# A change to a kernel

A Trainium2 kernel in raw Bass. Each change is traced through the code before it is run; then its result is given, and at the end why.

## The inputs

The reference program's inputs, by name, type and shape:

~~~text
x: float32 [4, 512, 256]
ctx_1024: float32 [4, 512, 256]
fside_BxSxS2_0: float32 [4, 512, 512]
mask_BxSxS2_ik1: int32 [4, 512, 512]
L0_attn_a_param: float32 [256]
L0_attn_w_in: float32 [8, 32, 32]
L0_attn_w_a: float32 [8, 32, 32]
L0_xattn_in_proj_w: float32 [768, 256]
L0_xattn_in_proj_b: float32 [768]
L0_xattn_out_w: float32 [256, 256]
L0_xattn_out_b: float32 [256]
L0_ffn_W_fc: float32 [1024, 256]
L0_ffn_b_fc: float32 [1024]
L0_ffn_A_fc: float32 [16, 256]
L0_ffn_B_fc: float32 [1024, 16]
L0_ffn_W_proj: float32 [256, 1024]
L0_ffn_b_proj: float32 [256]
L0_ffn_A_proj: float32 [16, 1024]
L0_ffn_B_proj: float32 [256, 16]
L1_attn_in_proj_weight: float32 [768, 256]
L1_attn_in_proj_bias: float32 [768]
L1_attn_out_proj_weight: float32 [256, 256]
L1_attn_out_proj_bias: float32 [256]
L1_xattn_wq_k: float32 [256, 256]
L1_xattn_wq_b: float32 [256]
L1_xattn_wk_k: float32 [256, 256]
L1_xattn_wk_b: float32 [256]
L1_xattn_wv_k: float32 [256, 256]
L1_xattn_wv_b: float32 [256]
L1_xattn_wo_k: float32 [256, 256]
L1_xattn_wo_b: float32 [256]
L1_ffn_g1: float32 [256]
L1_ffn_Wq: float32 [256, 256]
L1_ffn_Wdkv: float32 [256, 128]
L1_ffn_Wuk: float32 [128, 256]
L1_ffn_Wuv: float32 [128, 256]
L1_ffn_Wo: float32 [256, 256]
L1_ffn_g2: float32 [256]
L1_ffn_gate_w: float32 [256, 8]
L1_ffn_w1: float32 [8, 256, 512]
L1_ffn_w2: float32 [8, 512, 256]
~~~

## The kernel

This version passes the check below. Parts that the changes do not touch are left out, as marked.

~~~python
import concourse.bass as bass
from concourse import mybir
from contextlib import ExitStack
F32 = mybir.dt.float32
BF16 = mybir.dt.bfloat16
I32 = mybir.dt.int32
ALU = mybir.AluOpType
ACT = mybir.ActivationFunctionType
AX = mybir.AxisListType
P = 128
NB, S, D = 4, 512, 256
H, HD = 16, 16
NT = S // P
NC = D // P
G, J = 4, 4
F = 1024
NF = F // P
R = 16
LAT = 128
NE, EH = 8, 512
NH = EH // P
BANK = 512
QSCALE = 0.25
LN_EPS, RMS_EPS = 1e-5, 1e-6
LORA_SCALING = 2.0
QMAX = 127.0
ROUND = 1.5 * 2.0 ** 23
NEG = -998244352.0
LOWEST = -3.0e38
RMAX = bass.bass_isa.ReduceOp.max
Q_PARTS = (0, 0, 1, 1, 0, 2)
K_PARTS = (0, 1, 0, 1, 2, 0)
ROWS = len(Q_PARTS) * HD
Q_SLOPE = ROWS
K_SLOPE = ROWS + 3
ALL_ROWS = ROWS + 9
CLAMPED = {h: (0 if h < 7 else 1 if h < 9 else 2, 3 if h % 2 == 0 else 2) for h in range(11)}
CLAMP_AT = {}
# ... lines 39 to 42 left out
CLAMP_COLS = _at
PACK = [
    ("gates", 2 * NC * P), ("a_param", NC),
    ("l0_q", NC * D), ("l0_k", NC * D), ("l0_v", NC * D), ("l0_o", G * D),
    ("l0_qb", NC), ("l0_kb", NC), ("l0_vb", D), ("l0_ob", D),
    ("fc", NC * F), ("fc_b", NF), ("proj", NF * D), ("proj_b", D),
    ("l1_q", NC * D), ("l1_k", NC * D), ("l1_v", NC * D), ("l1_o", G * D),
    ("l1_qb", NC), ("l1_kb", NC), ("l1_vb", D), ("l1_ob", D),
    ("x_q", NC * D), ("x_k", NC * D), ("x_v", NC * D), ("x_o", G * D),
    ("x_qb", NC), ("x_kb", NC), ("x_vb", D), ("x_ob", D),
    ("m_q", NC * D), ("m_lat", NC * LAT), ("m_k", D), ("m_v", D), ("m_o", G * D),
    ("g1", D), ("g2", D), ("router", NC * NE), ("ident", P), ("before", NE * NE),
]
PACK_AT, _at = {}, 0
# ... lines 57 to 59 left out
PACK_COLS = _at
CONST = {"ident": 0, "tri_q": P, "tri_k": 2 * P}
CONST_COLS = 3 * P
WINDOW, ALIBI, MASKED, CAUSAL = range(4)
STEPS = {WINDOW: 1, ALIBI: NT, MASKED: NT, CAUSAL: NT}
KINDS = (WINDOW, ALIBI, MASKED, CAUSAL)
QUADS_BEFORE = {WINDOW: 0, ALIBI: G, MASKED: G * 5, CAUSAL: G * 9}
QUADS = G * 13
def corrections(h, q):
    first, n = CLAMPED.get(h, (NT, 0))
    return [(d, CLAMP_AT[h] + m * (S - first * P) + (d - first) * P) for d in range(first, q + 1) for m in range(n)]
# ... lines 71 to 90 left out
class Events:
    def __init__(self, ctx, nc, name, per_turn, once=0):
        self.sem = ctx.enter_context(nc.semaphore(name))
        self.per_turn, self.once, self.name = per_turn, once, name
    def at(self, turn, count):
        return turn * self.per_turn + (self.once + count)
class Steps:
    def __init__(self, counted):
        self.counted, self.count, self.turn = counted, 0, None
    def one(self):
        self.count += 1
        return 1
    def so_far(self):
        return self.count if self.turn is None else self.counted.at(self.turn, self.count)
    def begin(self, turn):
        assert self.count == self.counted.once, (self.counted.name, "once", self.count)
        self.count, self.turn = 0, turn
    def end(self):
        assert self.count == self.counted.per_turn, (self.counted.name, "per turn", self.count)
VECTOR_ONCE, VECTOR_TURN = 25, 185
ACT_ONCE, ACT_TURN = 3, 1
def decoder(nc, ins, out):
    ctx = ExitStack()
    with ctx:
        def sb(name, shape, dt=F32):
            return ctx.enter_context(nc.sbuf_tensor(name, shape, dt))
        def events(name, per_turn, once=0):
            return Events(ctx, nc, name, per_turn, once)
# ... lines 119 to 130 left out
        side = sb("side", [P, max(CLAMP_COLS // 2, 2 * NT * S + NT * S // 2)])
        w1 = sb("w1", [P, 2, NC, EH])
        w2 = sb("w2", [P, 2, NH, D])
        mx = sb("mx", [P, G, NT, J])
        mr = sb("mr", [P, NT, J])
        mp = sb("mp", [P, G, NT, 3, J], BF16)
        mrow = sb("mrow", [3 * J, S], BF16)
        stats = sb("stats", [P, NT, 6])
        mv = sb("mv", [P, NT, 2])
        ve = sb("ve", [P, NT])
        rstd = sb("rstd", [P, NT])
        half = sb("half", [P, NT])
        small = sb("small", [P, 24])
        logit = sb("logit", [P, 4, NT * NE])
        spare = sb("spare", [P, 88])
        comb = sb("comb", [P, NT, NE])
        gat = sb("gat", [P, 3, NT])
        ps = ctx.enter_context(nc.psum_tensor("ps", [P, 8 * BANK], F32))
        def bank(b, n=1):
            return ps[:, b * BANK:(b + n) * BANK]
        def w(name):
            at, n = PACK_AT[name]
            return pack[:, at:at + n]
        def w3(name, a):
            return w(name).rearrange("p (a n) -> p a n", a=a)
        def part(at, *dims):
            n = 1
            for d in dims:
                n *= d
            v = big[:, at:at + n]
            if len(dims) == 2:
                return v.rearrange("p (a b) -> p a b", a=dims[0])
            return v.rearrange("p (a b c) -> p a b c", a=dims[0], b=dims[1])
        tg = part(0, 2, NC, S)
        dec = part(2048, NC, S)
        stp = part(3072, NC, S)
        gx = part(4096, NC, S)
        st = part(5120, NC, S)
        qk = part(0, 2, NC, S)
        parts = big[:, 2048:2048 + 3072].bitcast(BF16).rearrange(
            "p (o i c s) -> p o i c s", o=2, i=3, c=NC)
        hid = part(0, NF, S)
        prob = part(0, 4, J, S)
        rank = big[:, 7168:7168 + 2 * NT * NE * NE].rearrange("p (a n) -> p a n", a=2)
        qtmp = big[:, 0:2048]
        lora = big[0:R, 2048:2048 + 2 * (D + F)]
        clamp = side[:, 0:CLAMP_COLS // 2].bitcast(BF16)
        grp = side[:, 0:NT * S].rearrange("p (a s) -> p a s", a=NT)
        neg = side[:, NT * S:2 * NT * S].rearrange("p (a s) -> p a s", a=NT)
        negt = side[:, 2 * NT * S:2 * NT * S + NT * S // 2].bitcast(BF16).rearrange(
            "p (a s) -> p a s", a=NT)
        rinv = xt[:, 0, :]
        base = ct[:, :, :].rearrange("p c (t d) -> p (c t) d", d=D)
        recip = y[:, 2:4, :].rearrange("p a n -> p (a n)")
        identf = w("ident")
        identb = const[:, CONST["ident"]:CONST["ident"] + P]
        tri_q = const[:, CONST["tri_q"]:CONST["tri_q"] + P]
        tri_k = const[:, CONST["tri_k"]:CONST["tri_k"] + P]
        s_w = events("weights_loaded", 0, 16)
        s_c = events("constants_loaded", 0, 16 * 5)
        s_set = events("buffers_set", 0, 4)
        s_amax = events("weight_max", 0, 2)
        s_amaxall = events("weight_max_everywhere", 0, 2)
        s_lora = events("lora_product", 0, 4)
        s_loraused = events("lora_used", 0, 4)
        s_sp = events("softplus_exp", 0, 2)
        s_prep = events("weights_prepared", 0, 1)
        s_x = events("inputs_loaded", 16 * 2)
        s_alibi = events("alibi_loaded", 16 * 2)
        s_side = events("group_and_mask_loaded", 16 * 3)
        s_vec = events("vector_steps", VECTOR_TURN, VECTOR_ONCE)
        s_act = events("scalar_steps", ACT_TURN, ACT_ONCE)
        s_gates = events("gates_ready", 1)
        s_decay = events("decay_ready", 1)
        s_sq = events("decay_squared", 1)
        s_mult = events("step_ready", 1)
        s_rg = events("recurrence_done", 1)
        s_z = events("output_tile_ready", 6 * NT)
        s_var = events("variance_ready", 8)
        s_rstd = events("rstd_ready", 8)
        s_norm = events("normalised_tile", 8 * NT)
        s_xtp = events("transposed", 6)
        s_xt = events("feature_major_ready", 6)
        s_bias = events("residual_plus_bias", 4)
        s_proj = events("projection_ready", 12)
        s_lat = events("latent_ready", 1)
        s_latc = events("latent_copied", 1)
        s_f = events("q_or_k_float", 2 * 4)
        s_p = [events(f"part_{i}_ready", 2 * 4) for i in range(3)]
        s_negt = events("mask_turned", 1)
        s_sum = events("latent_attention_added", 1)
        s_op = events("operands_loaded", 16 * 12 * 4)
        s_va = events("values_ready", 4)
        s_s = events("scores_ready", J * QUADS)
        s_max = events("maximum_taken", J * QUADS)
        s_mp = events("maximum_split", 4 * G)
        s_mt = events("maximum_transposed", 4 * G)
        s_mc = events("maximum_copied", 4 * G)
        s_md = events("maximum_in_operand", 16 * 4 * G)
        s_t = events("key_major_ready", 2 * QUADS)
        s_exp = events("exp_done", 2 * QUADS)
        s_pg = events("grouped_ready", G * NT)
        s_pv = events("values_summed", QUADS)
        s_o = events("heads_normalised", 4 * G)
        s_h = events("hidden_ready", NF + NE * NH)
        s_hc = events("hidden_done", NF + NE * NH)
        s_router = events("router_ready", 1)
        s_dif = events("router_shifted", 1)
        s_rexp = events("router_exp", 1)
        s_e = events("expert_tile", NE * NT)
        s_ec = events("expert_added", NE * NT)
        s_w1 = events("expert_loaded", 16 * 2 * NE)
        s_ss = events("squares_summed", 2)
        s_out = events("stored", 16)
        def quad(kind, g, s):
            return QUADS_BEFORE[kind] + g * STEPS[kind] + s
        block = ctx.enter_context(nc.Block())
        @block.sync
        def _(sp):
            sp.dma_start(pack[:, :], ins["pack"]).then_inc(s_w.sem, 16)
            sp.dma_start(lora, ins["lora"]).then_inc(s_c.sem, 16)
            sp.dma_start(const[:, :], ins["const"]).then_inc(s_c.sem, 16)
            sp.dma_start(ks[ROWS:ALL_ROWS, :, :], ins["k_rows"]).then_inc(s_c.sem, 16)
            sp.dma_start(qs[K_SLOPE:K_SLOPE + 3, :, :], ins["one_rows"]).then_inc(s_c.sem, 16)
            sp.dma_start(half[:, :], ins["half"]).then_inc(s_c.sem, 16)
            with sp.Fori(0, NB) as turn:
                def expert(e):
                    sp.dma_start(w1[:, e % 2, :, :], ins["w1"][e]).then_inc(s_w1.sem, 16)
                    sp.dma_start(w2[:, e % 2, :, :], ins["w2"][e]).then_inc(s_w1.sem, 16)
                def one(name):
                    return ins[name][bass.ds(turn, 1)].rearrange("a p n m -> (a p) n m")
                x_in, c_in = one("x"), one("c")
                sp.dma_start(xt[:, :, :], x_in).then_inc(s_x.sem, 16)
                sp.dma_start(ct[:, :, :], c_in).then_inc(s_x.sem, 16)
                sp.dma_start(clamp, ins["clamp"]).then_inc(s_alibi.sem, 16)
                expert(0)
                expert(1)
                for a, kind in enumerate(KINDS):
                    if kind == ALIBI:
                        sp.wait_ge(s_pv.sem, s_pv.at(turn, QUADS_BEFORE[ALIBI]))
                        sp.dma_start(qs[Q_SLOPE:Q_SLOPE + 3, :, :], ins["q_rows"]).then_inc(s_alibi.sem, 16)
                    if kind == MASKED:
                        sp.wait_ge(s_pv.sem, s_pv.at(turn, QUADS_BEFORE[MASKED]))
                        g_in, m_in, mt_in = one("group"), one("mask"), one("mask_t")
                        sp.dma_start(neg.bitcast(I32), m_in).then_inc(s_side.sem, 16)
                        sp.dma_start(grp.bitcast(I32), mt_in).then_inc(s_side.sem, 16)
                        sp.wait_ge(s_negt.sem, s_negt.at(turn, 1))
                        sp.dma_start(grp, g_in).then_inc(s_side.sem, 16)
                    for o, dst, slots in ((0, qs, Q_PARTS), (1, ks, K_PARTS)):
                        for i in range(3):
                            sp.wait_ge(s_p[i].sem, s_p[i].at(turn, 2 * a + o + 1))
                            for slot in range(6):
                                if slots[slot] == i:
                                    sp.dma_start(dst[slot * HD:(slot + 1) * HD, :, :], parts[:, o, i, :, :])\
                                      .then_inc(s_op.sem, 16)
                    at = Q_SLOPE + 6 if kind == ALIBI else ROWS
                    for g in range(G):
                        sp.wait_ge(s_mc.sem, s_mc.at(turn, G * a + g + 1))
                        sp.dma_start(qs[at:at + 3, J * g:J * g + J, :], mrow[:, :]).then_inc(s_md.sem, 16)
                for e in range(2, NE):
                    sp.wait_ge(s_e.sem, s_e.at(turn, NT * (e - 1)))
                    expert(e)
                o_out = out[bass.ds(turn, 1)].rearrange("a p n m -> (a p) n m")
                sp.wait_ge(s_norm.sem, s_norm.at(turn, 8 * NT))
                sp.dma_start(o_out, x[:, :, :]).then_inc(s_out.sem, 16)
                stored = sp.snap(s_out.at(turn, 16))
                sp.wait_ge(s_w.sem, 16)
                sp.wait_ge(s_out.sem, stored)
        @block.tensor
        def _(pe):
            def product(dst, lhs_rhs):
                for i, (lhs, rhs) in enumerate(lhs_rhs):
                    ins_ = pe.matmul(dst, lhs, rhs, start=(i == 0), stop=(i == len(lhs_rhs) - 1))
                return ins_
            pe.wait_ge(s_c.sem, 16 * 5)
            pe.wait_ge(s_w.sem, 16)
            a_fc, b_fc = lora[:, 0:D], lora[:, D:D + F]
            a_pr, b_pr = lora[:, D + F:D + 2 * F], lora[:, D + 2 * F:2 * D + 2 * F]
            for c in range(NC):
                for n in range(F // BANK):
                    i = pe.matmul(bank(2 * c + n), a_fc[:, c * P:(c + 1) * P], b_fc[:, n * BANK:(n + 1) * BANK],
                                  start=True, stop=True)
            i.then_inc(s_lora.sem, 1)
            for f in range(NF):
                i = pe.matmul(ps[:, 4 * BANK + f * D:4 * BANK + (f + 1) * D], a_pr[:, f * P:(f + 1) * P], b_pr,
                              start=True, stop=True)
            i.then_inc(s_lora.sem, 1)
            pe.wait_ge(s_prep.sem, 1)
            with pe.Fori(0, NB) as turn:
                gates = w("gates").rearrange("p (g c n) -> p g c n", g=2, c=NC)
                pe.wait_ge(s_x.sem, s_x.at(turn, 16 * 2))
                for g in range(2):
                    for c in range(NC):
                        i = pe.matmul(bank(2 * g + c), gates[:, g, c, :], xt[:, c, :], start=True, stop=True)
                i.then_inc(s_gates.sem, 1)
                pe.wait_ge(s_rg.sem, s_rg.at(turn, 1))
                for t in range(NT):
                    for c in range(NC):
                        i = pe.transpose(ps[:, 4 * BANK + t * D + c * P:4 * BANK + t * D + (c + 1) * P],
                                         xt[:, c, t * P:(t + 1) * P], identf)
                    i.then_inc(s_z.sem, 1)
                def to_feature_major(n, norm, src):
                    for t in range(NT):
                        pe.wait_ge(s_norm.sem, s_norm.at(turn, NT * norm + t + 1))
                        for c in range(NC):
                            i = pe.transpose(ps[:, (6 + c) * BANK + t * P:(6 + c) * BANK + (t + 1) * P],
                                             src[:, t, c * P:(c + 1) * P], identf)
                    i.then_inc(s_xtp.sem, 1)
                    pe.wait_ge(s_xt.sem, s_xt.at(turn, n + 1))
                def project(a, q, k, v, q_src, kv_src, nk=NC):
                    for c in range(NC):
                        i = product(bank(c), [(q[:, n, c * P:(c + 1) * P], q_src[:, n, :]) for n in range(NC)])
                    i.then_inc(s_proj.sem, 1)
                    for c in range(NC):
                        i = product(bank(2 + c), [(k[:, n, c * P:(c + 1) * P], kv_src[:, n, :]) for n in range(nk)])
                    i.then_inc(s_proj.sem, 1)
                    for t in range(NT):
                        i = product(ps[:, 4 * BANK + t * D:4 * BANK + (t + 1) * D],
                                    [(kv_src[:, n, t * P:(t + 1) * P], v[:, n, :]) for n in range(nk)])
                    i.then_inc(s_proj.sem, 1)
                def attend(a, kind):
                    rows = ALL_ROWS - 3 if kind == ALIBI else ROWS
                    pe.wait_ge(s_op.sem, s_op.at(turn, 16 * 12 * (a + 1)))
                    pe.wait_ge(s_va.sem, s_va.at(turn, a + 1))
                    if kind == ALIBI:
                        pe.wait_ge(s_alibi.sem, s_alibi.at(turn, 32))
                    score, key = J * QUADS_BEFORE[kind], 2 * QUADS_BEFORE[kind]
                    for what, g, s in steps_of(kind):
                        heads = range(J * g, J * g + J)
                        if what == "S":
                            for h in heads:
                                if score >= 2:
                                    pe.wait_ge(s_max.sem, s_max.at(turn, score - 1))
                                dst = bank(score % 2)
                                if kind == WINDOW:
                                    for q in range(NT):
                                        t = slice(q * P, (q + 1) * P)
                                        i = pe.matmul(dst[:, t], qs[0:rows, h, t], ks[0:rows, h, t], start=True, stop=True)
                                elif kind == CAUSAL:
                                    t = slice(s * P, (s + 1) * P)
                                    pe.matmul(dst[:, 0:(s + 1) * P], qs[0:rows, h, t], ks[0:rows, h, 0:(s + 1) * P],
                                              start=True, stop=False)
                                    i = pe.matmul(dst[:, t], identb, tri_q, start=False, stop=True)
                                else:
                                    t = slice(s * P, (s + 1) * P)
                                    fix = corrections(h, s) if kind == ALIBI else []
                                    i = pe.matmul(dst, qs[0:rows, h, t], ks[0:rows, h, :], start=True, stop=not fix)
                                    for m, (d, col) in enumerate(fix):
                                        i = pe.matmul(dst[:, (s - d) * P:(s - d + 1) * P], clamp[:, col:col + P], identb,
                                                      start=False, stop=(m == len(fix) - 1))
                                i.then_inc(s_s.sem, 1)
                                score += 1
                        elif what == "M":
                            pe.wait_ge(s_mp.sem, s_mp.at(turn, G * a + g + 1))
                            if g > 0:
                                pe.wait_ge(s_mc.sem, s_mc.at(turn, G * a + g))
                            rows_out = bank(2).bitcast(BF16)
                            for q in range(NT):
                                i = pe.transpose(rows_out[0:3 * J, q * P:(q + 1) * P],
                                                 mp[:, g, q, :, :].rearrange("p i j -> p (i j)"), identb)
                            i.then_inc(s_mt.sem, 1)
                        elif what == "T":
                            pe.wait_ge(s_md.sem, s_md.at(turn, 16 * (G * a + g + 1)))
                            for n in range(J):
                                h = J * g + n
                                if n % 2 == 0 and key >= 2:
                                    pe.wait_ge(s_exp.sem, s_exp.at(turn, key - 1))
                                dst = bank(4 + 2 * (key % 2) + n % 2)
                                if kind == WINDOW:
                                    for q in range(NT):
                                        t = slice(q * P, (q + 1) * P)
                                        i = pe.matmul(dst[:, t], ks[0:rows + 3, h, t], qs[0:rows + 3, h, t], start=True, stop=True)
                                else:
                                    t = slice(s * P, (s + 1) * P)
                                    lo = s * P if kind == CAUSAL else 0
                                    d, np_ = CLAMPED.get(h, (NT, 0)) if kind == ALIBI else (NT, 0)
                                    fixed = [(d, p) for p in range(np_) if d + s < NT]
                                    if kind == MASKED:
                                        pe.matmul(dst, identb, negt[:, s, :], start=True, stop=False)
                                    i = pe.matmul(dst[:, lo:S], ks[0:rows + 3, h, t], qs[0:rows + 3, h, lo:S],
                                                  start=(kind != MASKED), stop=(kind != CAUSAL and not fixed))
                                    if kind == CAUSAL:
                                        i = pe.matmul(dst[:, t], identb, tri_k, start=False, stop=True)
                                    for m, (d, p) in enumerate(fixed):
                                        width = S - d * P
                                        col = CLAMP_AT[h] + p * width
                                        i = pe.matmul(dst[:, (d + s) * P:S], identb, clamp[:, col:col + S - (d + s) * P],
                                                      start=False, stop=(m == len(fixed) - 1))
                                if n % 2 == 1:
                                    i.then_inc(s_t.sem, 1)
                                    key += 1
                        else:
                            q_ = quad(kind, g, s)
                            pe.wait_ge(s_exp.sem, s_exp.at(turn, 2 * (q_ + 1)))
                            if kind == MASKED:
                                pe.wait_ge(s_pg.sem, s_pg.at(turn, NT * g + s + 1))
                            if s == 0 and (a or g):
                                pe.wait_ge(s_o.sem, s_o.at(turn, G * a + g))
                            slot = q_ % 2 if kind == MASKED else q_ % 3
                            first, last = s == 0, s == STEPS[kind] - 1
                            if kind == WINDOW:
                                for q in range(NT):
                                    t = slice(q * P, (q + 1) * P)
                                    for n in range(J):
                                        i = pe.matmul(bank(3)[32 * n:32 * n + 32, t], va[:, q, J * g + n, :],
                                                      prob[:, slot, n, t], start=True, stop=True, tile_position=(0, 32 * n))
                            elif kind == MASKED:
                                for n in range(J):
                                    pe.matmul(bank(3)[32 * n:32 * n + 32, :], ones[:, :], prob[:, slot, n, :],
                                              start=first, stop=False, tile_position=(0, 32 * n), skip_group_check=True)
                                for n in range(J):
                                    i = pe.matmul(bank(3)[32 * n:32 * n + 16, :], va[:, s, J * g + n, 0:HD],
                                                  prob[:, 2 + slot, n, :], start=False, stop=last,
                                                  tile_position=(0, 32 * n), skip_group_check=True)
                            else:
                                lo = s * P if kind == CAUSAL else 0
                                for n in range(J):
                                    i = pe.matmul(bank(3)[32 * n:32 * n + 32, lo:S], va[:, s, J * g + n, :],
                                                  prob[:, slot, n, lo:S], start=first, stop=last, tile_position=(0, 32 * n))
                            i.then_inc(s_pv.sem, 1)
                def project_out(a, wo):
                    pe.wait_ge(s_o.sem, s_o.at(turn, G * (a + 1)))
                    for t in range(NT):
                        i = product(ps[:, 4 * BANK + t * D:4 * BANK + (t + 1) * D],
                                    [(ot[:, g, t * P:(t + 1) * P], wo[:, g, :]) for g in range(G)])
                        i.then_inc(s_z.sem, 1)
                to_feature_major(0, 0, x)
                project(0, w3("l0_q", NC), w3("l0_k", NC), w3("l0_v", NC), xt, ct)
                attend(0, WINDOW)
                project_out(0, w3("l0_o", G))
                to_feature_major(1, 1, x)
                fc, proj = w3("fc", NC), w3("proj", NF)
                for m in range(NF):
                    if m >= 4:
                        pe.wait_ge(s_hc.sem, s_hc.at(turn, m - 3))
                    i = product(bank(m % 4), [(fc[:, n, m * P:(m + 1) * P], xt[:, n, :]) for n in range(NC)])
                    i.then_inc(s_h.sem, 1)
                pe.wait_ge(s_hc.sem, s_hc.at(turn, NF))
                for t in range(NT):
                    i = product(ps[:, 4 * BANK + t * D:4 * BANK + (t + 1) * D],
                                [(hid[:, m, t * P:(t + 1) * P], proj[:, m, :]) for m in range(NF)])
                    i.then_inc(s_z.sem, 1)
                to_feature_major(2, 2, x)
                project(1, w3("l1_q", NC), w3("l1_k", NC), w3("l1_v", NC), xt, xt)
                attend(1, ALIBI)
                project_out(1, w3("l1_o", G))
                to_feature_major(3, 3, x)
                project(2, w3("x_q", NC), w3("x_k", NC), w3("x_v", NC), xt, ct)
                pe.wait_ge(s_negt.sem, s_negt.at(turn, 1))
                attend(2, MASKED)
                project_out(2, w3("x_o", G))
                to_feature_major(4, 5, y)
                product(bank(6), [(w3("m_lat", NC)[:, n, :], xt[:, n, :]) for n in range(NC)]).then_inc(s_lat.sem, 1)
                pe.wait_ge(s_latc.sem, s_latc.at(turn, 1))
                lat = ct[:, 0:1, :]
                project(3, w3("m_q", NC), w3("m_k", 1), w3("m_v", 1), xt, lat, nk=1)
                attend(3, CAUSAL)
                project_out(3, w3("m_o", G))
                to_feature_major(5, 6, y)
                router = w3("router", NC)
                for t in range(NT):
                    i = product(bank(6)[:, t * NE:(t + 1) * NE], [(xt[:, n, t * P:(t + 1) * P], router[:, n, :]) for n in range(NC)])
                i.then_inc(s_router.sem, 1)
                def up(e):
                    pe.wait_ge(s_w1.sem, s_w1.at(turn, 32 * (e + 1)))
                    for m in range(NH):
                        pe.wait_ge(s_hc.sem, s_hc.at(turn, NF + NH * e + m - 3))
                        i = product(bank(m), [(w1[:, e % 2, n, m * P:(m + 1) * P], xt[:, n, :]) for n in range(NC)])
                        i.then_inc(s_h.sem, 1)
                def down(e):
                    pe.wait_ge(s_hc.sem, s_hc.at(turn, NF + NH * (e + 1)))
                    if e == 1:
                        pe.wait_ge(s_dif.sem, s_dif.at(turn, 1))
                    for t in range(NT):
                        if e >= 2:
                            pe.wait_ge(s_ec.sem, s_ec.at(turn, NT * (e - 2) + 2 * (t // 2) + 2))
                        b = (4 if e % 2 == 0 else 6) * BANK
                        i = product(ps[:, b + t * D:b + (t + 1) * D],
                                    [(hid[:, NH * (e % 2) + m, t * P:(t + 1) * P], w2[:, e % 2, m, :]) for m in range(NH)])
                        i.then_inc(s_e.sem, 1)
                up(0)
                for e in range(NE):
                    if e + 1 < NE:
                        up(e + 1)
                    down(e)
        @block.scalar
        def _(act):
            step = Steps(s_act)
            act.wait_ge(s_sp.sem, 1)
            act.activation(small[:, 2:4], small[:, 0:2], ACT.Exp, scale=-1.0).then_inc(s_act.sem, step.one())
            act.wait_ge(s_act.sem, step.so_far())
            act.activation(small[:, 4:6], small[:, 2:4], ACT.Copy, bias=1.0).then_inc(s_act.sem, step.one())
            act.wait_ge(s_act.sem, step.so_far())
            act.activation(small[:, 6:8], small[:, 4:6], ACT.Ln).then_inc(s_act.sem, step.one())
            act.wait_ge(s_prep.sem, 1)
            with act.Fori(0, NB) as turn:
                step.begin(turn)
                act.wait_ge(s_gates.sem, s_gates.at(turn, 1))
                act.activation(tg.rearrange("p g c s -> p (g c s)"), bank(0, 4), ACT.Tanh, scale=0.5).then_inc(s_act.sem, step.one())
                act.wait_ge(s_act.sem, step.so_far())
                for c in range(NC):
                    i = act.activation(dec[:, c, :], tg[:, 1, c, :], ACT.Exp, bias=small[:, 12 + c:13 + c],
                                       scale=small[:, 12 + c:13 + c])
                i.then_inc(s_decay.sem, 1)
                act.wait_ge(s_sq.sem, s_sq.at(turn, 1))
                for c in range(NC):
                    i = act.activation(stp[:, c, :], stp[:, c, :], ACT.Sqrt, bias=small[:, 14:15], scale=-0.25)
                i.then_inc(s_mult.sem, 1)
                def copy_xt(n):
                    act.wait_ge(s_xtp.sem, s_xtp.at(turn, n + 1))
                    act.activation(xt[:, :, :].rearrange("p c s -> p (c s)"), bank(6, 2), ACT.Copy).then_inc(s_xt.sem, 1)
                def squares():
                    for t in range(NT):
                        i = act.activation(big[:, 6144 + t * D:6144 + (t + 1) * D], x[:, t, :], ACT.Square, accum_out=ve[:, t:t + 1])
                    return i
                def split(a, qb, kb):
                    for o, (b, scale) in enumerate(((qb, QSCALE), (kb, 1.0))):
                        act.wait_ge(s_proj.sem, s_proj.at(turn, 3 * a + o + 1))
                        for c in range(NC):
                            bias = b[:, c:c + 1] if b is not None else 0.0
                            i = act.activation(parts[:, o, 0, c, :], bank(2 * o + c), ACT.Identity, bias=bias, scale=scale)
                        i.then_inc(s_p[0].sem, 1)
                        for c in range(NC):
                            bias = b[:, c:c + 1] if b is not None else 0.0
                            i = act.activation(qk[:, o, c, :], bank(2 * o + c), ACT.Identity, bias=bias, scale=scale)
                        i.then_inc(s_f.sem, 1)
                def attend(a, kind):
                    key = 2 * QUADS_BEFORE[kind]
                    for what, g, s in steps_of(kind):
                        if what == "M":
                            act.wait_ge(s_mt.sem, s_mt.at(turn, G * a + g + 1))
                            if a or g:
                                act.wait_ge(s_md.sem, s_md.at(turn, 16 * (G * a + g)))
                            act.activation(mrow[:, :], bank(2)[0:3 * J, :].bitcast(BF16)[:, 0:S], ACT.Copy)\
                               .then_inc(s_mc.sem, 1)
                        elif what == "T":
                            q_ = quad(kind, g, s)
                            ring = 2 if kind == MASKED else 3
                            slot = q_ % ring
                            if q_ - ring >= QUADS_BEFORE[kind]:
                                act.wait_ge(s_pv.sem, s_pv.at(turn, q_ - ring + 1))
                            lo = s * P if kind == CAUSAL else 0
                            for pair in range(2):
                                act.wait_ge(s_t.sem, s_t.at(turn, key + 1))
                                src = bank(4 + 2 * (key % 2), 2).rearrange("p (j s) -> p j s", j=2)
                                act.activation(prob[:, slot, 2 * pair:2 * pair + 2, lo:S], src[:, :, lo:S], ACT.Exp)\
                                   .then_inc(s_exp.sem, 1)
                                key += 1
                copy_xt(0)
                split(0, small[:, 8:10], w("l0_kb"))
                attend(0, WINDOW)
                copy_xt(1)
                for m in range(NF):
                    act.wait_ge(s_h.sem, s_h.at(turn, m + 1))
                    act.activation(hid[:, m, :], bank(m % 4), ACT.Gelu, bias=w("fc_b")[:, m:m + 1]).then_inc(s_hc.sem, 1)
                copy_xt(2)
                split(1, small[:, 10:12], w("l1_kb"))
                attend(1, ALIBI)
                copy_xt(3)
                split(2, small[:, 16:18], w("x_kb"))
                attend(2, MASKED)
                act.wait_ge(s_norm.sem, s_norm.at(turn, 5 * NT))
                squares().then_inc(s_ss.sem, 1)
                copy_xt(4)
                act.wait_ge(s_lat.sem, s_lat.at(turn, 1))
                act.activation(ct[:, 0, :], bank(6), ACT.Copy).then_inc(s_latc.sem, 1)
                split(3, None, None)
                attend(3, CAUSAL)
                act.wait_ge(s_sum.sem, s_sum.at(turn, 1))
                squares().then_inc(s_ss.sem, 1)
                copy_xt(5)
                act.wait_ge(s_dif.sem, s_dif.at(turn, 1))
                act.activation(logit[:, 2, :], logit[:, 1, :], ACT.Exp).then_inc(s_rexp.sem, 1)
                for e in range(NE):
                    for m in range(NH):
                        if m == 0 and e >= 2:
                            act.wait_ge(s_e.sem, s_e.at(turn, NT * (e - 1)))
                        act.wait_ge(s_h.sem, s_h.at(turn, NF + NH * e + m + 1))
                        act.activation(hid[:, NH * (e % 2) + m, :], bank(m), ACT.Silu).then_inc(s_hc.sem, 1)
                step.end()
        @block.gpsimd
# ... lines 612 to 622 left out
                def inverse_root(n):
                    pool.wait_ge(s_var.sem, s_var.at(turn, n + 1))
                    pool.tensor_tensor(rstd[:, :], ve[:, :], half[:, :], ALU.pow).then_inc(s_rstd.sem, 1)
                def add_bias(n, name):
                    pool.wait_ge(s_xtp.sem, s_xtp.at(turn, n + 1))
                    pool.tensor_tensor(x[:, :, :], x[:, :, :], w(name).rearrange("p (a n) -> p a n", a=1)
                                       .to_broadcast([P, NT, D]), ALU.add).then_inc(s_bias.sem, 1)
# ... lines 630 to 635 left out
        def _(dve):
# ... lines 637 to 683 left out
            with dve.Fori(0, NB) as turn:
                step.begin(turn)
                carried = []
                def carry():
                    dve.memset(spare[:, len(carried):len(carried) + 1], 0.0)
                    carried.append(0)
                def z(t):
                    return ps[:, 4 * BANK + t * D:4 * BANK + (t + 1) * D]
# ... lines 692 to 717 left out
                def layer_norm(n, zi):
                    for t in range(NT):
                        if t % 2 == 0:
                            dve.wait_ge(s_z.sem, s_z.at(turn, NT * zi + t + 2))
                        if zi and t == 0:
                            dve.wait_ge(s_bias.sem, s_bias.at(turn, zi))
                        if zi:
                            dve.tensor_tensor(y[:, t, :], z(t), x[:, t, :], ALU.add).then_inc(s_vec.sem, step.one())
                    if zi:
                        dve.wait_ge(s_vec.sem, step.so_far())
                    moments(n, (lambda t: y[:, t, :]) if zi else z)
                def rms_norm(n, k, gain):
                    dve.wait_ge(s_ss.sem, s_ss.at(turn, k + 1))
                    dve.tensor_scalar(ve[:, :], ve[:, :], 1.0 / D, RMS_EPS, ALU.mult, ALU.add).then_inc(s_var.sem, 1)
                    dve.wait_ge(s_rstd.sem, s_rstd.at(turn, n + 1))
                    for t in range(NT):
                        dve.scalar_tensor_tensor(y[:, t, :], x[:, t, :], rstd[:, t:t + 1], w(gain), ALU.mult, ALU.mult)\
                           .then_inc(s_norm.sem, 1)
# ... lines 736 to 833 left out
                dve.wait_ge(s_router.sem, s_router.at(turn, 1))
                dve.tensor_copy(lg, bank(6)[:, 0:NT * NE]).then_inc(s_vec.sem, step.one())
                dve.wait_ge(s_vec.sem, step.so_far())
                dve.tensor_reduce(gat[:, 0, :], lg.rearrange(te, t=NT), AX.X, ALU.max).then_inc(s_vec.sem, step.one())
                l3 = lg.rearrange(te, t=NT)
                dve.wait_ge(s_vec.sem, step.so_far())
                for t in range(NT):
                    i = dve.tensor_scalar(ld[:, t * NE:(t + 1) * NE], lg[:, t * NE:(t + 1) * NE], gat[:, 0, t:t + 1], None,
                                          ALU.subtract)
                i.then_inc(s_dif.sem, 1)
                for t in range(NT):
                    other = l3[:, t:t + 1, :].to_broadcast([P, NE, NE])
                    own = l3[:, t, :].rearrange("p (e a) -> p e a", a=1).to_broadcast([P, NE, NE])
                    for i, op in enumerate((ALU.is_gt, ALU.is_equal)):
                        dve.tensor_tensor(rank[:, i, t * NE * NE:(t + 1) * NE * NE].rearrange("p (e f) -> p e f", e=NE),
                                                    other, own, op).then_inc(s_vec.sem, step.one())
                dve.wait_ge(s_vec.sem, step.so_far())
                for t in range(NT):
                    r1 = rank[:, 1, t * NE * NE:(t + 1) * NE * NE]
                    dve.tensor_tensor(r1, r1, w("before"), ALU.mult).then_inc(s_vec.sem, step.one())
                dve.wait_ge(s_vec.sem, step.so_far())
                dve.tensor_tensor(rank[:, 0, :], rank[:, 0, :], rank[:, 1, :], ALU.add).then_inc(s_vec.sem, step.one())
                dve.wait_ge(s_vec.sem, step.so_far())
                dve.tensor_reduce(lr, rank[:, 0, :].rearrange("p (a f) -> p a f", f=NE), AX.X, ALU.add).then_inc(s_vec.sem, step.one())
                dve.wait_ge(s_vec.sem, step.so_far())
                dve.wait_ge(s_rexp.sem, s_rexp.at(turn, 1))
# ... lines 860 to 865 left out
                for t in range(NT):
                    dve.tensor_scalar(comb[:, t, :], lr[:, t * NE:(t + 1) * NE], gat[:, 2, t:t + 1], None, ALU.mult).then_inc(s_vec.sem, step.one())
                dve.wait_ge(s_vec.sem, step.so_far())
                for e in range(NE):
                    for t in range(NT):
                        if t % 2 == 0:
                            dve.wait_ge(s_e.sem, s_e.at(turn, NT * e + t + 2))
                        if e > 0:
                            dve.wait_ge(s_ec.sem, s_ec.at(turn, NT * (e - 1) + t + 1))
                        b = (4 if e % 2 == 0 else 6) * BANK
                        dve.scalar_tensor_tensor(y[:, t, :], ps[:, b + t * D:b + (t + 1) * D], comb[:, t, e:e + 1],
                                                 base[:, t, :] if e == 0 else y[:, t, :], ALU.mult, ALU.add)\
                           .then_inc(s_ec.sem, 1)
                dve.wait_ge(s_ec.sem, s_ec.at(turn, NE * NT))
                moments(7, lambda t: y[:, t, :])
                step.end()
def by_heads(np, v):
    a = v.reshape(v.shape[:-1] + (H // NC, NC, HD))
    return np.ascontiguousarray(np.moveaxis(a, (-3, -2, -1), (-1, -3, -2))).reshape(v.shape)
def lay_out(np, i):
    def rows(m):
        return np.ascontiguousarray(m.reshape(m.shape[0] // P, P, -1).transpose(1, 0, 2)).reshape(P, -1)
    def padded(m):
        out = np.zeros((G, J, 32, D), np.float32)
        out[:, :, 0:HD] = m.reshape(G, J, HD, D)
        return np.ascontiguousarray(out.reshape(G, P, D).transpose(1, 0, 2)).reshape(P, G * D)
    def column(v):
        return np.ascontiguousarray(v.reshape(-1, P).T)
    def everywhere(v):
        return np.broadcast_to(v.reshape(1, -1), (P, v.size))
    def diagonal(m):
        out = np.zeros((NC, P, P), np.float32)
        for h in range(8):
            c, at = h // 4, 32 * (h % 4)
            out[c, at:at + 32, at:at + 32] = m[h]
        return np.ascontiguousarray(out.transpose(1, 0, 2)).reshape(P, NC * P)
    w0, b0 = i["L0_xattn_in_proj_w"], i["L0_xattn_in_proj_b"]
    w1, b1 = i["L1_attn_in_proj_weight"], i["L1_attn_in_proj_bias"]
    p = {
        "gates": np.concatenate([diagonal(i["L0_attn_w_in"]), diagonal(i["L0_attn_w_a"])], 1),
# ... lines 906 to 911 left out
        "router": rows(i["L1_ffn_gate_w"]), "ident": np.eye(P, dtype=np.float32),
        "before": everywhere(np.tril(np.ones((NE, NE), np.float32), -1)),
    }
    for name, wq, wk, wv, wo, bq, bk, bv, bo in (
        ("l0", w0[:D].T, w0[D:2 * D].T, w0[2 * D:].T, i["L0_xattn_out_w"].T,
         b0[:D], b0[D:2 * D], b0[2 * D:], i["L0_xattn_out_b"]),
        ("l1", w1[:D].T, w1[D:2 * D].T, w1[2 * D:].T, i["L1_attn_out_proj_weight"].T,
         b1[:D], b1[D:2 * D], b1[2 * D:], i["L1_attn_out_proj_bias"]),
        ("x", i["L1_xattn_wq_k"], i["L1_xattn_wk_k"], i["L1_xattn_wv_k"], i["L1_xattn_wo_k"],
# ... lines 921 to 926 left out
    def tiles(a):
        return np.ascontiguousarray(a.reshape(NB, a.shape[1] // P, P, a.shape[2]).transpose(0, 2, 1, 3))
    return {
# ... lines 930 to 933 left out
        "mask": tiles(i["mask_BxSxS2_ik1"]), "mask_t": tiles(i["mask_BxSxS2_ik1"].transpose(0, 2, 1)),
        "w1": np.ascontiguousarray(i["L1_ffn_w1"].reshape(NE, NC, P, EH).transpose(0, 2, 1, 3)),
        "w2": np.ascontiguousarray(i["L1_ffn_w2"].reshape(NE, NH, P, D).transpose(0, 2, 1, 3)),
    } | constants(np)
def constants(np):
    bf16 = mybir.dt.np(BF16)
    def in_parts(v):
        out = []
        for _ in range(3):
            out.append(v.astype(bf16))
            v = (v - out[-1].astype(np.float32)).astype(np.float32)
        return out
# ... lines 946 to 960 left out
def kernel(**inputs):
# ... lines 962 to 966 left out
    ins = {name: nc.dram_tensor(f"in_{name}", a.shape, mybir.dt.from_np(a.dtype), kind="ExternalInput").ap()
           for name, a in arrays.items()}
    out = nc.dram_tensor("out", (NB, P, NT, D), F32, kind="ExternalOutput").ap()
    decoder(nc, ins, out)
    result = run_bass_kernel_spmd(nc, [{f"in_{name}": a for name, a in arrays.items()}], core_ids=[0])
    tokens = result.results[0]["out"]
    return np.ascontiguousarray(tokens.transpose(0, 2, 1, 3)).reshape(NB, S, D)
~~~

## The check

Each version is built for the chip and then run in the instruction-level simulator with its race detector on. The run must end, and the outputs must be finite and agree with the reference within bounds. A version can fail by a data race, a semaphore race, a deadlock, NaN or inf, wrong values, a read of memory that it has not written, or a refusal by the build. The simulator fills memory that was never written with NaN and refuses most reads of bytes that still belong to an earlier tile.

## Change 1, to the kernel above

~~~diff
--- before.py
+++ after.py
@@ -239,7 +239,8 @@
         s_rexp = events("router_exp", 1)
         s_e = events("expert_tile", NE * NT)
         s_ec = events("expert_added", NE * NT)
-        s_w1 = events("expert_loaded", 16 * 2 * NE)
+        s_w1 = events("expert_up_loaded", 16 * NE)
+        s_w2 = events("expert_down_loaded", 16 * NE)
         s_ss = events("squares_summed", 2)
         s_out = events("stored", 16)
         def quad(kind, g, s):
@@ -254,17 +255,23 @@
             sp.dma_start(qs[K_SLOPE:K_SLOPE + 3, :, :], ins["one_rows"]).then_inc(s_c.sem, 16)
             sp.dma_start(half[:, :], ins["half"]).then_inc(s_c.sem, 16)
             with sp.Fori(0, NB) as turn:
-                def expert(e):
+                def expert_up(e):
+                    if e >= 2:
+                        sp.wait_ge(s_h.sem, s_h.at(turn, NF + NH * (e - 1)))
                     sp.dma_start(w1[:, e % 2, :, :], ins["w1"][e]).then_inc(s_w1.sem, 16)
-                    sp.dma_start(w2[:, e % 2, :, :], ins["w2"][e]).then_inc(s_w1.sem, 16)
+                def expert_down(e):
+                    if e >= 2:
+                        sp.wait_ge(s_e.sem, s_e.at(turn, NT * (e - 1)))
+                    sp.dma_start(w2[:, e % 2, :, :], ins["w2"][e]).then_inc(s_w2.sem, 16)
                 def one(name):
                     return ins[name][bass.ds(turn, 1)].rearrange("a p n m -> (a p) n m")
                 x_in, c_in = one("x"), one("c")
                 sp.dma_start(xt[:, :, :], x_in).then_inc(s_x.sem, 16)
                 sp.dma_start(ct[:, :, :], c_in).then_inc(s_x.sem, 16)
                 sp.dma_start(clamp, ins["clamp"]).then_inc(s_alibi.sem, 16)
-                expert(0)
-                expert(1)
+                for e in range(2):
+                    expert_up(e)
+                    expert_down(e)
                 for a, kind in enumerate(KINDS):
                     if kind == ALIBI:
                         sp.wait_ge(s_pv.sem, s_pv.at(turn, QUADS_BEFORE[ALIBI]))
@@ -288,8 +295,8 @@
                         sp.wait_ge(s_mc.sem, s_mc.at(turn, G * a + g + 1))
                         sp.dma_start(qs[at:at + 3, J * g:J * g + J, :], mrow[:, :]).then_inc(s_md.sem, 16)
                 for e in range(2, NE):
-                    sp.wait_ge(s_e.sem, s_e.at(turn, NT * (e - 1)))
-                    expert(e)
+                    expert_up(e)
+                    expert_down(e)
                 o_out = out[bass.ds(turn, 1)].rearrange("a p n m -> (a p) n m")
                 sp.wait_ge(s_norm.sem, s_norm.at(turn, 8 * NT))
                 sp.dma_start(o_out, x[:, :, :]).then_inc(s_out.sem, 16)
@@ -492,12 +499,13 @@
                     i = product(bank(6)[:, t * NE:(t + 1) * NE], [(xt[:, n, t * P:(t + 1) * P], router[:, n, :]) for n in range(NC)])
                 i.then_inc(s_router.sem, 1)
                 def up(e):
-                    pe.wait_ge(s_w1.sem, s_w1.at(turn, 32 * (e + 1)))
+                    pe.wait_ge(s_w1.sem, s_w1.at(turn, 16 * (e + 1)))
                     for m in range(NH):
                         pe.wait_ge(s_hc.sem, s_hc.at(turn, NF + NH * e + m - 3))
                         i = product(bank(m), [(w1[:, e % 2, n, m * P:(m + 1) * P], xt[:, n, :]) for n in range(NC)])
                         i.then_inc(s_h.sem, 1)
                 def down(e):
+                    pe.wait_ge(s_w2.sem, s_w2.at(turn, 16 * (e + 1)))
                     pe.wait_ge(s_hc.sem, s_hc.at(turn, NF + NH * (e + 1)))
                     if e == 1:
                         pe.wait_ge(s_dif.sem, s_dif.at(turn, 1))
~~~

### Trace

1. The diff, hunk by hunk.
- Events: `s_w1` drops from 16 * 2 * NE (256) to 16 * NE (128) per turn, and `s_w2` is new with 128 per turn.
- SP, prologue: `expert` is split into `expert_up` (writes `w1[:, e % 2]`, increments `s_w1`) and `expert_down` (writes `w2[:, e % 2]`, increments `s_w2`). For e >= 2 each carries its own wait, on `s_h` and `s_e`. The issue order for e = 0, 1 stays w1(0), w2(0), w1(1), w2(1).
- SP, later loads: the common wait on `s_e` at NT * (e - 1) is gone, replaced by the waits inside the two functions.
- PE: `up(e)` waits `s_w1` at 16 * (e + 1) instead of 32 * (e + 1). `down(e)` gains a wait on `s_w2` at 16 * (e + 1).

2. Semaphore totals per turn. `expert_up` runs for e = 0, 1 and then 2..7, so 8 loads of 16 give 128. `expert_down` runs the same 8 times, also 128. With `at(turn, count)` = turn * per_turn + count, turn 0 waits at 16, 32, ..., 128 and turn 1 starts at 144, which is 128 + 16. The last wait of turn 3 is 512, and 4 * 128 are posted. All totals agree. One semaphore is added to 58 named ones, under the 256 on the core, of which some are reserved (the Trainium skill, "Trainium Architecture — The Big Picture").

3. Is `w1` slot e % 2 free when w1(e) is issued? The only reader is `up`, with `w1[:, e % 2, n, ...]`.
- First, e = 2: the wait is `s_h` at turn * 40 + 8 + 4 * 1 = 12. `s_h` gets 8 increments from the `fc` loop, then 4 from `up(0)`. The twelfth is on the last product of `up(0)`, m = 3.
- Middle, e = 5: NF + NH * 4 = 24, reached when `up(0)` to `up(3)` have finished. Slot 1 was last read by `up(3)`.
- Last, e = 7: 8 + 24 = 32, after `up(5)`, the last reader of slot 1.

The increment rides on the last matmul of a product. The Trainium skill, under "TensorE: Matmul & The Clock Gate", states that matmuls start and complete in program order, so the earlier reads are finished too. Could `fc` reach 12 alone? It posts exactly NF = 8. The slot is free.

4. Could the LDWEIGHTS pull-ahead let a later read of the slot run before its load? `up(2)` has `pe.wait_ge(s_w1.sem, ... 48)` ahead of its matmuls in the same queue, so the new data is read behind the wait. That is the read that matters, and it sits behind an explicit wait.

5. Is `w2` slot e % 2 free when w2(e) is issued? The reader is `down(e)` with `w2[:, e % 2, m, :]`. For e = 2, `s_e` at 4 means the four tiles of `down(0)` are complete. For e = 5, 16 means `down(0)` to `down(3)`. For e = 7, 24 means `down(0)` to `down(5)`, and slot 1 was last read by `down(5)`. This is the old wait value, kept for exactly this buffer.

6. Across turns, w1(0) and w2(0) of turn 1 carry no wait. At the end of turn 0 SP executes `sp.wait_ge(s_norm.sem, s_norm.at(turn, 8 * NT))`. Normalisation 7 follows DVE's `dve.wait_ge(s_ec.sem, s_ec.at(turn, NE * NT))`, each `s_ec` follows `s_e`, and the last `s_e` is from `down(7)`, issued after `up(7)`. All reads of both slots precede it. `up(7)` also waited for 128 on `s_w1` and `down(7)` for 128 on `s_w2`, so no load of turn 0 is still open.

7. Who now covers the landing of w2 before `down` reads it? The old `up(e)` wait covered both loads. The replacement is the first line of `down(e)`: `s_w2` at 16 for e = 0, 64 for e = 3, 128 for e = 7. Every `w2` read lies behind its own load's count.

8. Deadlock. PE order is up0, up1, down0, up2, down1, up3, down2, ..., up7, down6, down7. SP order after the attention part is w1(2), w2(2), w1(3), w2(3), and so on.
- up2 needs w1(2), which needs `s_h` 12, posted by up0.
- down2 needs w2(2), which needs `s_e` 4 from down0.
- up3 needs w1(3); SP gets there past w2(2) (down0) and `s_h` 16 (up1), both before up3 in PE order.
- up4 needs w1(4), behind w2(3) with `s_e` 8 from down1, and `s_h` 20 from up2. PE has passed both before up4.
- up7 needs w1(7), behind w2(6) with `s_e` 20 (down4) and `s_h` 32 (up5). PE order places down4 before up6.

ScalarE still gets `s_e` at NT * (e - 1) before overwriting `hid`, and DVE's `s_ec` waits are unchanged. No cycle appears.

9. Can a wait be met by the wrong load's increments? At `up(0)`, `s_w1` >= 16 with w1(0) and w1(1) both possibly open. The DMA page of the Trainium skill warns that two DMAs in flight on one semaphore can fill each other's count. On silicon that is a genuine weakness. What did the change add? Before, `up(0)` waited for 32 with four loads (64 increments) on the same semaphore and SP queue, nothing else ordering their completions against that wait. So the earlier version has this overlap, and the check accepted it: a prefix wait over loads issued in order by one queue is not reported.

10. Does the overlap widen later? Formerly w1(3) waited for `s_e` 8, which follows `up(2)`'s wait, so w1(2) had landed. Now w1(3) needs only `s_h` 16 and `s_e` 4, met while PE may still sit at `up(2)`'s wait for 48. So w1(2) and w1(3) can be open together, and the same goes for later neighbours. `w2` behaves differently: w2(4) needs `down(2)`, which waited for 48, yet w2(2) and w2(3) may overlap, since w2(3) needs only down1. Each is the step 9 form: same queue, same semaphore, increments of 16, wait on the issue-order prefix. It is more frequent, but not of a new kind. With that order, the 48 belongs to w1(0), w1(1), w1(2).

11. Operands, shapes and memory are unchanged: the two DMA statements are moved verbatim but for the semaphore of the `w2` load. `s_h` is incremented only by PE and now has SP as a second waiter, which alters no count. `Steps` counters for DVE and ScalarE are untouched, so the asserts hold.

12. Forecast. Slot reuse, counts and progress all close. The riskiest new access is the load of w1(3) while w1(2) may be open on `s_w1`. Its slot is closed by `s_h.at(turn, NF + NH * (e - 1))`, and its count has the prefix form already present in `up(0)`. A pass is expected, with a semaphore race as the remaining danger.

Verdict before the run: it passes the check (chance of passing: 80 in 100).

### Result

The version failed with a semaphore race.

~~~text
SemaphoreRace: SP (I-264) increments semaphore 155:expert_up_loaded from 48 to 64 and is not ordered after PE (I-3362)'s wait for it >= 48, which can be met by SP (I-254) (incremented it to 48) and also by this update: on hardware the wait may pass after either.
~~~

## Trying a fix

Step 10 found this overlap. I-3362 is `up(2)`'s wait for 48 in turn 0, I-254 loads w1(2), I-264 loads w1(3). Step 10 names the same overlap for `s_w2`. Both get one semaphore per slot, which keeps the early loads that waiting on SP would delay.

~~~diff
--- before.py
+++ after.py
@@ -240,6 +240,6 @@
         s_e = events("expert_tile", NE * NT)
         s_ec = events("expert_added", NE * NT)
-        s_w1 = events("expert_up_loaded", 16 * NE)
-        s_w2 = events("expert_down_loaded", 16 * NE)
+        s_w1 = [events(f"expert_up_{i}_loaded", 16 * NE // 2) for i in range(2)]
+        s_w2 = [events(f"expert_down_{i}_loaded", 16 * NE // 2) for i in range(2)]
         s_ss = events("squares_summed", 2)
         s_out = events("stored", 16)
@@ -259,9 +259,9 @@
                     if e >= 2:
                         sp.wait_ge(s_h.sem, s_h.at(turn, NF + NH * (e - 1)))
-                    sp.dma_start(w1[:, e % 2, :, :], ins["w1"][e]).then_inc(s_w1.sem, 16)
+                    sp.dma_start(w1[:, e % 2, :, :], ins["w1"][e]).then_inc(s_w1[e % 2].sem, 16)
                 def expert_down(e):
                     if e >= 2:
                         sp.wait_ge(s_e.sem, s_e.at(turn, NT * (e - 1)))
-                    sp.dma_start(w2[:, e % 2, :, :], ins["w2"][e]).then_inc(s_w2.sem, 16)
+                    sp.dma_start(w2[:, e % 2, :, :], ins["w2"][e]).then_inc(s_w2[e % 2].sem, 16)
                 def one(name):
                     return ins[name][bass.ds(turn, 1)].rearrange("a p n m -> (a p) n m")
@@ -500,5 +500,5 @@
                 i.then_inc(s_router.sem, 1)
                 def up(e):
-                    pe.wait_ge(s_w1.sem, s_w1.at(turn, 16 * (e + 1)))
+                    pe.wait_ge(s_w1[e % 2].sem, s_w1[e % 2].at(turn, 16 * (e // 2 + 1)))
                     for m in range(NH):
                         pe.wait_ge(s_hc.sem, s_hc.at(turn, NF + NH * e + m - 3))
@@ -506,5 +506,5 @@
                         i.then_inc(s_h.sem, 1)
                 def down(e):
-                    pe.wait_ge(s_w2.sem, s_w2.at(turn, 16 * (e + 1)))
+                    pe.wait_ge(s_w2[e % 2].sem, s_w2[e % 2].at(turn, 16 * (e // 2 + 1)))
                     pe.wait_ge(s_hc.sem, s_hc.at(turn, NF + NH * (e + 1)))
                     if e == 1:
~~~

Each slot's next load is issued behind `s_h` or `s_e` increments from the product that followed the wait for the previous load, so no two loads share a semaphore in flight. Across turns `s_norm` gives that order. Each semaphore gets four loads, 64 per turn, and the waits run 16, 32, 48, 64. Two more semaphores are needed, which should fit. Issue order and slot waits stay, so a new deadlock is unlikely; a second hidden race is the remaining risk. Chance of passing: 92 in 100.

The patched version passed the check.

The run confirms that one semaphore per slot for `s_w1` and `s_w2` removes the race and uncovers no second one; the patched version was not run on a chip. The patch cures the fault and gives up nothing of the change: the split waits and the earlier loads stay, at the price of two more semaphores. The `s_w2` half was not run alone, so the run does not prove it needed.

## Why change 1 failed

An increment that a `>=` wait did not count is safe if it is ordered after that wait or after the increments that the wait counted; w1(3)'s is ordered after neither, and the message states the race that is left. Before change 1, w1(3) waited for `s_e` 8, which `down(1)` posts after `up(2)` has passed its wait.

A chip would be exposed (not run): by the Trainium skill's "DMA: Bandwidth & Descriptors", early engine completions of a later DMA can fill an earlier one's count, so `up(2)` could multiply stale weights in slot 0.

The trace in hindsight. Step 10 found the exact pair ("So w1(2) and w1(3) can be open together") and dismissed it as "not of a new kind". That leaned on step 9's "a prefix wait over loads issued in order by one queue is not reported", a checker rule that nothing printed states and the message refutes. Step 9 had also cited the skill's warning and then set it aside.

Step 10's likening of w1(3) to the loads before `up(0)` was unsound too. w1(1) is issued at the start of the turn, and PE waits for many later SP loads through `s_op` before `up(0)`, which step 9's "nothing else ordering their completions against that wait" overlooked. PE waits for no load issued after w1(3) before `up(2)`'s 48. Why the checker accepted the early loads is not shown.

Step 10's "`w2` behaves differently" is false: w1(4) likewise needs `up(2)`, and w2(3) is as unordered against `down(2)`'s wait as w1(3) is against `up(2)`'s. The patched version removes that second exposure. Step 4's "the new data is read behind the wait" is false as well, since `up(2)`'s wait can pass before w1(2) has fully landed. Step 7's "Every `w2` read lies behind its own load's count" is false for the same reason, since w2(3) can help to fill `down(2)`'s 48, and so are step 10's "the 48 belongs to w1(0), w1(1), w1(2)" and step 12's claim that the counts close. Step 10 did trace `s_h.at(turn, NF + NH * (e - 1))` for e = 3 against `up(2)`'s wait, and that overlap is the race.

To carry over. When a change lets a DMA be issued earlier, check for every wait on its semaphore that the next increment is issued only after that wait has passed or after the loads it counts have landed, or that the waiting engine has already waited for later loads of the same queue on the same SDMA engines, as PE has through `s_op` before `up(0)`; a slot that is free to overwrite does not make the count safe.
